# A change to a kernel

A Trainium2 kernel in Tile for eight cores. Each change is traced through the code before it is run; then its result is given, and at the end why.

## The reference

~~~python
import numpy as np
import jax
import jax.numpy as jnp
def _softmax(x, axis=-1):
    return jax.nn.softmax(x, axis=axis)
def _gelu(x):
    return jax.nn.gelu(x, approximate=True)
def _silu(x):
    return jax.nn.silu(x)
def _sigmoid(x):
    return jax.nn.sigmoid(x)
def _layernorm(x, axis=-1, eps=1e-05):
    m = jnp.mean(x, axis=axis, keepdims=True)
    v = jnp.var(x, axis=axis, keepdims=True)
    return (x - m) / jnp.sqrt(v + eps)
def _scatter_add(tgt, idx, src, axis=0):
    return tgt.at[idx].add(src)
def _segment_sum(src, seg, n):
    return jax.ops.segment_sum(src, seg, n)
kernel_name = 'mk_rec_standalone_d1_rec_r8_cd14e1'
def setup_float32(seed: int=0):
    np.random.seed(seed)
    _w = jnp.asarray
    def _rec_inputs():
        import jax
        import jax.numpy as jnp
        _rk = jax.random.key(0)
        r_F = -7.10856e-05 + 0.999911 * jax.random.normal(jax.random.fold_in(_rk, 1), (2048, 64, 128), jnp.float32)
        return r_F
    r_F = _rec_inputs()
    def _L0_rec_setup():
        import jax, jax.numpy as jnp
        import numpy as np
        B, NF, D = (1024, 64, 128)
        key = jax.random.key(0)
        k1, k2, k3, k4 = jax.random.split(key, 4)
        F = jax.random.normal(k1, (B, NF, D), dtype=jnp.float32)
        W = jax.random.normal(k2, (NF, NF, D), dtype=jnp.float32) * 0.05
        K_w = jax.random.normal(k3, (D, D), dtype=jnp.float32) * (1.0 / np.sqrt(D))
        Q_w = jax.random.normal(k4, (D, D), dtype=jnp.float32) * (1.0 / np.sqrt(D))
        return {'F': F, 'W': W, 'K_w': K_w, 'Q_w': Q_w}
    _L0_rec_all = _L0_rec_setup()
    _L0_rec_in = {k: v for k, v in _L0_rec_all.items() if k in ('W', 'K_w', 'Q_w')}
    del _L0_rec_all
    return {'r_F': r_F, 'L0_rec_W': _L0_rec_in['W'], 'L0_rec_K_w': _L0_rec_in['K_w'], 'L0_rec_Q_w': _L0_rec_in['Q_w']}
def reference_float32(r_F, L0_rec_W, L0_rec_K_w, L0_rec_Q_w):
    import jax
    import jax.numpy as jnp
    def _L0_rec_ref(F, W, K_w, Q_w):
        import jax, jax.numpy as jnp
        import numpy as np
        B, NF, D = (1024, 64, 128)
        Kf = jnp.einsum('bjd,ed->bje', F, K_w)
        S = jnp.einsum('bid,bjd->bij', F, Kf)
        out = jnp.einsum('bij,ijd->bid', S, W)
        out = out + jnp.einsum('bid,ed->bie', F, Q_w)
        return out
    y = _L0_rec_ref(r_F, L0_rec_W, L0_rec_K_w, L0_rec_Q_w)
    return y
_drawn_inputs = setup_float32
def setup_float32(seed=0):
    import zlib
    import numpy as np
    out = dict(_drawn_inputs(seed))
    spreads = {}
    factors = {}
    for name, (base, spread) in spreads.items():
        noise = np.random.default_rng([zlib.crc32(name.encode()), seed]).standard_normal(out[name].shape)
        drawn = base * np.exp(spread * noise) if base else spread * noise
        out[name] = jnp.asarray(drawn.astype(out[name].dtype))
    for name, factor in factors.items():
        out[name] = (out[name] * factor).astype(out[name].dtype)
    return out
def setup_inputs():
    return {k: jnp.asarray(v).astype(jnp.bfloat16) for k, v in setup_float32(0).items()}
def reference(**inputs):
    out = reference_float32(**{k: v.astype(jnp.float32) for k, v in inputs.items()})
    return jax.tree.map(lambda v: v.astype(jnp.bfloat16), out)
~~~

## The kernel

This version passes the check below.

~~~python
import contextlib
import numpy as np
from concourse import mybir
import concourse.bass as bass
from concourse.kernels.custom_comms.operand import get_peer_info
from concourse.libnrt import PhysicalAddress
from concourse.replica_groups import logical_to_physical_core_id
from concourse.masks import make_identity
BF = mybir.dt.bfloat16
F32 = mybir.dt.float32
ET = mybir.EngineType
NF, D = 64, 128
ROUNDS = [16, 16, 16] + [32] * 7
NE = 6
NR = len(ROUNDS)
STARTS = np.cumsum([0] + ROUNDS)[:-1].tolist()
EARLY = sum(ROUNDS[:NE])
LATE = sum(ROUNDS[NE:])
RU = 6
FBUFS = 3
UNITS = [(r, slice(t, t + 8)) for r, nb in enumerate(ROUNDS) for t in range(0, nb // 2, 8)]
def pieces(r, ts):
    return [slice(0, 4), slice(4, 8)] if r < 3 else [ts]
def input_shard_spec():
    return {}
def diag(ap, step, n):
    l = [list(x) for x in ap.ap]
    return bass.AP(ap.tensor, ap.offset, l[:2] + [[step, n]] + l[2:])
def rank_pa(arm, rank):
    logical = arm.logical - arm.logical % 8 + rank
    phys = logical_to_physical_core_id(logical, arm.node_id_4)
    return PhysicalAddress.from_phys(phys, node_id=arm.node_id_4)
def batch0(rank, r):
    if r < NE:
        return 8 * STARTS[r] + rank * ROUNDS[r]
    return 8 * EARLY + 7 * (STARTS[r] - EARLY) + (rank - 1) * ROUNDS[r]
def rows(x, b0, nb):
    return x[b0:b0 + nb].rearrange("b (h t) d -> (b h) t d", t=nb // 2)
def kernel(tc, ins, outs):
    nc = tc.nc
    F, W, Kw, Qw = ins["r_F"], ins["L0_rec_W"], ins["L0_rec_K_w"], ins["L0_rec_Q_w"]
    out = outs[0]
    with contextlib.ExitStack() as es:
        E = es.enter_context
        const = E(tc.sbuf_pool(name="const", bufs=1))
        opool = E(tc.sbuf_pool(name="opool", bufs=1))
        work = E(tc.sbuf_pool(name="work", bufs=1))
        loads = E(tc.sbuf_pool(name="loads", bufs=1))
        rpool = E(tc.sbuf_pool(name="rpool", bufs=1))
        psum = E(tc.psum_pool(name="psum", bufs=1))
        osb = [opool.tile([128, nb // 2, D], BF, name=f"o{r}") for r, nb in enumerate(ROUNDS)]
        recv = [rpool.tile([128, 7, 8, D], BF, name=f"recv{k}") for k in range(RU)]
        wt = [const.tile([128, 16, D], BF, name=f"wt{k}") for k in range(2)]
        wsh = [const.tile([128, 2, D], BF, name=f"wsh{k}") for k in range(2)]
        ksb = const.tile([128, D], BF, name="ksb")
        qsb = const.tile([128, D], BF, name="qsb")
        qT = const.tile([128, D], BF, name="qT")
        ident = const.tile([128, 128], BF, name="ident")
        warm = const.tile([128, 512], BF, name="warm")
        scr = const.tile([128, 8], BF, name="scr")
        fts = {}
        def f_tile(r):
            T = ROUNDS[r] // 2
            bufs = 3 if T == 8 else FBUFS
            fts[r] = loads.tile([128, T, D], BF, name=f"f{T}", tag=f"f{T}", bufs=bufs)
        n_first = sum(1 for nb in ROUNDS[:NE] if nb == 16)
        for r in range(NE):
            f_tile(r)
        pid = nc.scalar.partition_id()
        lsem = {r: tc.alloc_semaphore(f"ld{r}") for r in range(NE, NR)}
        def load_f(r):
            f_tile(r)
            n = ROUNDS[r]
            with tc.tile_critical(name=f"load{r}", done={(lsem[r], 16): [fts[r]]}):
                nc.scalar.dma_start(
                    out=fts[r][:], in_=rows(F[bass.ds(pid * n + batch0(0, r), n)], 0, n),
                    cond=(pid != 0), cond_hint=True).then_inc(lsem[r], 16)
        E(tc.manual_schedule())
        NU = len(UNITS)
        NC = NU - RU
        NP = sum(len(pieces(*u)) for u in UNITS)
        cc = E(tc.collective(replica_groups=[list(range(8))], shared_outs=[x[:] for x in recv] + [x[:] for x in wt],
                             sems=NP + NC + 3, alternate_barrier_sems=True))
        it = iter(cc.sems)
        rs = [[next(it) for _ in pieces(*u)] for u in UNITS]
        cs = [next(it) for _ in range(NC)]
        wsem = [next(it) for _ in range(2)]
        done = next(it)
        make_identity(nc, ident[:])
        nc.vector.memset(warm[:], 0.0)
        nc.gpsimd.dma_start(out=ksb[:], in_=Kw[:, :])
        nc.scalar.copy(scr[:], warm[:, 0:8])
        st = {nb: [const.tile([128, 32, 128], BF, name=f"st{nb}_{k}") for k in range(2)] for nb in (16, 32)}
        nc.vector.memset(st[16][0][:], 0.0)
        nc.gpsimd.memset(st[16][1][:], 0.0)
        for arm in tc.SwitchCoreId([ET.SP], n=128):
            me = arm.logical % 8
            nc.sync.dma_start(out=fts[0][:], in_=rows(F, batch0(me, 0), 16))
            for k in range(2):
                for h in range(2):
                    i0 = h * 32 + (me // 2) * 8 + k * 4 + (me % 2) * 2
                    last_shard = nc.sync.dma_start(out=wsh[k][h * 64:h * 64 + 64],
                                                   in_=W[i0:i0 + 2].rearrange("i j d -> j i d"))
            nc.sync.dma_start(out=qsb[:], in_=Qw[:, :])
            nc.sync.dma_start(out=fts[1][:], in_=rows(F, batch0(me, 1), ROUNDS[1]))
            for r in (2, 3):
                ld = nc.sync.dma_start(out=fts[r][:], in_=rows(F, batch0(me, r), ROUNDS[r]))
                tc.add_manual_dep(ld.ins, last_shard.ins.name, mybir.DependencyInfo(
                    mybir.DependencyClass.Sync, mybir.DependencyReason.DATA))
        for k in range(2):
            inc = cc.remote_dma_broadcast_einops(wt[k][:].rearrange("p (r u) d -> p r (u d)", r=8),
                                                 wsh[k][:].rearrange("p u d -> p (u d)"),
                                                 remote_sem=wsem[k], repeat="R p f -> S p R f")
            cc.wait_inc(wsem[k], inc, acquire=[wt[k][:]])
        nc.gpsimd.memset(st[32][0][:], 0.0)
        def evac(e, o, i):
            return nc.vector.tensor_copy(o, i) if e == 0 else nc.scalar.copy(o, i)
        pw = psum.tile([128, 512], F32, name="pw", tag="o1")
        def filler(n):
            for _ in range(n):
                nc.tensor.matmul(pw[:, 0:128], warm[:, 0:128], warm[:, 0:128], start=True, stop=True)
        ctx, left = {}, {}
        def begin(r):
            nb = ROUNDS[r]
            c = dict(nb=nb, T=nb // 2, nih=128 // nb, A=64 // nb, g={})
            c["ft"] = work.tile([128, nb, 64], BF, name="ft", tag="ft", bufs=3)
            c["ftc"] = c["ft"][:].rearrange("d b i -> d (b i)")
            c["ftf"] = c["ft"][:].rearrange("d b (h t) -> d (b h) t", t=c["T"])
            c["S"] = st[nb][sum(1 for x in ROUNDS[:r] if x == nb) % 2]
            ctx[r] = c
        def TR(r, k):
            c = ctx[r]
            if r == 0:
                for h in range(2):
                    p = psum.tile([128, 4, 128], BF, name="pft", tag=f"{('ft', 's')[h]}{k}")
                    for t in range(2):
                        nc.tensor.transpose(p[:, t, :], fts[r][:, k * 4 + h * 2 + t, :], ident[:])
                    t0 = k * 4 + h * 2
                    evac(h, c["ftf"][:, :, t0:t0 + 2].rearrange("d p t -> d t p"), p[:, 0:2])
                return
            p = psum.tile([128, 4, 128], BF, name="pft", tag=f"ft{k % 2}")
            for t in range(4):
                nc.tensor.transpose(p[:, t, :], fts[r][:, k * 4 + t, :], ident[:])
            evac(k % 2, c["ftf"][:, :, k * 4:k * 4 + 4].rearrange("d p t -> d t p"), p[:])
        def G(r, ch):
            c = ctx[r]
            pg = psum.tile([128, 512], F32, name="pg", tag=f"g{ch % 2}")
            nc.tensor.matmul(pg[:], ksb[:], c["ftc"][:, ch * 512:(ch + 1) * 512], start=True, stop=True)
            c["g"][ch] = work.tile([128, 512], BF, name="g", tag=f"g{ch % 2}", bufs=2)
            n = 256 if r == 0 else 512
            for h in range(512 // n):
                evac((ch + h) % 2 if r else h, c["g"][ch][:, h * n:(h + 1) * n], pg[:, h * n:(h + 1) * n])
        def SS(r, ch):
            c = ctx[r]
            A, T, nih, e, g = c["A"], c["T"], c["nih"], ch % 2, c["g"][ch]
            ps = psum.tile([128, 4, 128], F32, name="ps", tag=f"s{e}")
            for q in range(4):
                b = ch * 512 + q * 128
                nc.tensor.matmul(ps[:, q, :], c["ftc"][:, b:b + 128], g[:, q * 128:q * 128 + 128],
                                 start=(q == 0), stop=(q == 3))
            n = T // (2 if r == 0 else 1)
            for t0 in range(0, T, n):
                for bp in range(2):
                    for ihp in range(2):
                        hs = slice(ihp * 64, ihp * 64 + 64)
                        c0 = bp * 64 + ihp * 32
                        src = ps[bp * 64:bp * 64 + 64, :, c0:c0 + 32].rearrange(
                            "p q (a t) -> p q a t", a=A)[:, :, :, t0:t0 + n]
                        b0 = ch * 8 + bp
                        base = c["S"][hs, t0 * A:(t0 + n) * A:A].rearrange("p t (b h) -> p h b t", h=nih)[
                            :, ihp * A, b0:ch * 8 + 8:2]
                        evac(e, diag(base, 128 + 1, A), src)
        def O(r, k):
            c = ctx[r]
            A, T, S = c["A"], c["T"], c["S"]
            po = psum.tile([128, 4, 128], F32, name="po", tag=f"o{k % 2}")
            for t in range(4):
                for a in range(A):
                    x = a * T + k * 4 + t
                    nc.tensor.matmul(po[:, t, :], S[:, (k * 4 + t) * A + a, :], wt[(x >> 2) & 1][:, (x >> 3) * 4 + (x & 3), :], start=(t == 0 and a == 0), stop=False)
            for t in range(4):
                nc.tensor.matmul(po[:, t, :], c["ftf"][:, :, k * 4 + t], qT[:], start=False, stop=(t == 3))
            n = 2 if (r, k) == (0, 0) else 4
            for h in range(4 // n):
                left[r] = evac((k + h) % 2, osb[r][:, k * 4 + h * n:k * 4 + h * n + n, :], po[:, h * n:h * n + n])
        def C(r):
            return ROUNDS[r] // 8
        def run(items):
            for x in items:
                x[0](*x[1:])
        def load(r):
            if NE <= r < NR:
                load_f(r)
        def load_next():
            for arm in tc.SwitchCoreId([ET.SP], n=128):
                me = arm.logical % 8
                for r in range(4, NE):
                    ld = nc.sync.dma_start(out=fts[r][:], in_=rows(F, batch0(me, r), ROUNDS[r]))
                    if me:
                        tc.add_manual_dep(ld.ins, left[r - 4].ins.name, mybir.DependencyInfo(
                            mybir.DependencyClass.Sync, mybir.DependencyReason.DATA))
        def q_transpose():
            pq = psum.tile([128, 128], BF, name="pq", tag="g0")
            nc.tensor.transpose(pq[:], qsb[:], ident[:])
            nc.vector.tensor_copy(qT[:], pq[:])
        def zero(t):
            nc.vector.tensor_copy(t.rearrange("p (a b) d -> p a (b d)", b=4),
                                  warm[:].unsqueeze(1).to_broadcast([128, 4, 512]))
        run([(filler, 18), (begin, 0), (TR, 0, 0), (TR, 0, 1), (filler, 6),
             (G, 0, 0), (G, 0, 1), (filler, 4), (SS, 0, 0), (SS, 0, 1),
             (q_transpose,), (filler, 8), (O, 0, 0), (begin, 1), (TR, 1, 0), (TR, 1, 1), (O, 0, 1), (G, 1, 0), (G, 1, 1),
             (begin, 2), (TR, 2, 0), (TR, 2, 1), (SS, 1, 0), (SS, 1, 1), (zero, st[32][1][:, :16]), (G, 2, 0), (G, 2, 1),
             (O, 1, 0), (SS, 2, 0), (SS, 2, 1), (begin, 3), (TR, 3, 0), (TR, 3, 1), (zero, st[32][1][:, 16:]),
             (O, 1, 1), (load_next,), (TR, 3, 2), (TR, 3, 3), (O, 2, 0), (G, 3, 0), (G, 3, 1),
             (O, 2, 1), (SS, 3, 0), (SS, 3, 1), (G, 3, 2), (G, 3, 3), (begin, 4), (TR, 4, 0), (TR, 4, 1),
             (SS, 3, 2), (SS, 3, 3), (TR, 4, 2), (TR, 4, 3)])
        for r in range(3, NR):
            n1, n2 = r + 1 < NR, r + 2 < NR
            if n2:
                begin(r + 2)
            def opt(on, *items):
                if on:
                    run(items)
            O(r, 0)
            opt(n1, (G, r + 1, 0), (G, r + 1, 1))
            O(r, 1)
            opt(n1, (SS, r + 1, 0), (SS, r + 1, 1), (G, r + 1, 2), (G, r + 1, 3))
            opt(n2, (TR, r + 2, 0), (TR, r + 2, 1))
            O(r, 2)
            opt(n1, (SS, r + 1, 2), (SS, r + 1, 3))
            opt(n2, (TR, r + 2, 2), (TR, r + 2, 3))
            O(r, 3)
            load(r + 3)
        SP = nc.sync
        def store(r, q0, q1, buf, ts):
            nb, T, n = ROUNDS[r], ROUNDS[r] // 2, q1 - q0
            b0 = batch0(q0, r)
            dst = out[b0:b0 + n * nb].rearrange("(q b) (h t) d -> q (b h) t d", q=n, t=T)
            dst = dst.rearrange("q p t d -> p q t d")[:, :, ts]
            SP.dma_start(out=dst.rearrange("p q t d -> p q (t d)"), in_=buf.rearrange("p q t d -> p q (t d)"))
        for arm in tc.SwitchCoreId([ET.Pool, ET.SP], n=128):
            me = arm.logical % 8
            if me == 0:
                infos = [(rank_pa(arm, q), get_peer_info(arm.pa, rank_pa(arm, q)).peer_dma_mask) for q in range(1, 8)]
                tot = sum(bin(get_peer_info(pa, arm.pa).peer_dma_mask).count("1") for pa, _ in infos)
                cc.wait_entry_barrier(synchronizes=[x[:] for x in recv])
                def arrive(u):
                    r, ts = UNITS[u]
                    for sem, p in zip(rs[u], pieces(r, ts)):
                        cc.wait_inc(sem, tot, acquire=[recv[u % RU][:, :, p.start - ts.start:p.stop - ts.start]])
                for u in range(RU):
                    arrive(u)
                for u, (r, ts) in enumerate(UNITS):
                    buf = recv[u % RU]
                    if r < NE:
                        for p in pieces(r, ts):
                            store(r, 0, 1, osb[r][:, p].unsqueeze(1), p)
                    for p in pieces(r, ts):
                        step = max(1, 8 // (p.stop - p.start))
                        for q in range(1, 8, step):
                            q1 = min(q + step, 8)
                            store(r, q, q1, buf[:, q - 1:q1 - 1, p.start - ts.start:p.stop - ts.start], p)
                    if u < NC:
                        for pa, m in infos:
                            cc.remote_sem_update(cs[u], pid=pa.pnc, routing_id=pa.rid,
                                                 dma_engine_mask=m & -m, release=[buf[:]], local_sem=done)
                        arrive(u + RU)
                cc.wait_inc(done, 7 * NC, block_collective=True)
            else:
                dst = rank_pa(arm, 0)
                m = get_peer_info(arm.pa, dst).peer_dma_mask
                for u, (r, ts) in enumerate(UNITS):
                    if u >= RU:
                        cc.wait_inc(cs[u - RU], 1, block_collective=True)
                    for sem, p in zip(rs[u], pieces(r, ts)):
                        cc.remote_dma(recv[u % RU][:, me - 1, p.start - ts.start:p.stop - ts.start], osb[r][:, p],
                                      remote_sem=sem, pid=dst.pnc, routing_id=dst.rid, dma_engine_mask=m)
~~~

## The check

Each version is built for the chip and then run in the instruction-level simulator with its race detector on. The run must end, and the outputs must be finite and agree with the reference within bounds. A version can fail by a data race, a semaphore race, a deadlock, NaN or inf, wrong values, a read of memory that it has not written, or a refusal by the build. The simulator fills memory that was never written with NaN and refuses most reads of bytes that still belong to an earlier tile. Tile gives a tile its slot at its first write; tiles of one tag take their slots in the order in which the code first writes them, while other ready work may be reordered; a deadlock over slots is found when the kernel is built.

## Change 1, to the kernel above

~~~diff
--- before.py
+++ after.py
@@ -10,15 +10,19 @@
 F32 = mybir.dt.float32
 ET = mybir.EngineType
 NF, D = 64, 128
-ROUNDS = [16, 16, 16] + [32] * 7
-NE = 6
+ROUNDS = [16, 16, 16] + [32] * 7 + [16]
+NE = 4
 NR = len(ROUNDS)
-STARTS = np.cumsum([0] + ROUNDS)[:-1].tolist()
 EARLY = sum(ROUNDS[:NE])
-LATE = sum(ROUNDS[NE:])
 RU = 6
-FBUFS = 3
+FBUFS = 2
 UNITS = [(r, slice(t, t + 8)) for r, nb in enumerate(ROUNDS) for t in range(0, nb // 2, 8)]
+def ranks(r):
+    return range(8) if r < NE else range(4, 8) if r == NR - 1 else range(1, 8)
+def groups(r):
+    if r == 0:
+        return [[(1, 2), (6, 8)], [(2, 6)]]
+    return [[(max(1, ranks(r)[0]), 8)]]
 def pieces(r, ts):
     return [slice(0, 4), slice(4, 8)] if r < 3 else [ts]
 def input_shard_spec():
@@ -32,8 +36,10 @@
     return PhysicalAddress.from_phys(phys, node_id=arm.node_id_4)
 def batch0(rank, r):
     if r < NE:
-        return 8 * STARTS[r] + rank * ROUNDS[r]
-    return 8 * EARLY + 7 * (STARTS[r] - EARLY) + (rank - 1) * ROUNDS[r]
+        return 8 * sum(ROUNDS[:r]) + rank * ROUNDS[r]
+    if r == NR - 1:
+        return 8 * EARLY + (rank - 4) * ROUNDS[r]
+    return 8 * EARLY + 4 * ROUNDS[-1] + 7 * sum(ROUNDS[NE:r]) + (rank - 1) * ROUNDS[r]
 def rows(x, b0, nb):
     return x[b0:b0 + nb].rearrange("b (h t) d -> (b h) t d", t=nb // 2)
 def kernel(tc, ins, outs):
@@ -64,10 +70,10 @@
             bufs = 3 if T == 8 else FBUFS
             fts[r] = loads.tile([128, T, D], BF, name=f"f{T}", tag=f"f{T}", bufs=bufs)
         n_first = sum(1 for nb in ROUNDS[:NE] if nb == 16)
-        for r in range(NE):
+        for r in range(NE + 1):
             f_tile(r)
         pid = nc.scalar.partition_id()
-        lsem = {r: tc.alloc_semaphore(f"ld{r}") for r in range(NE, NR)}
+        lsem = {r: tc.alloc_semaphore(f"ld{r}") for r in range(NE + 1, NR)}
         def load_f(r):
             f_tile(r)
             n = ROUNDS[r]
@@ -78,11 +84,11 @@
         E(tc.manual_schedule())
         NU = len(UNITS)
         NC = NU - RU
-        NP = sum(len(pieces(*u)) for u in UNITS)
+        NP = sum(len(pieces(*u)) * len(groups(u[0])) for u in UNITS)
         cc = E(tc.collective(replica_groups=[list(range(8))], shared_outs=[x[:] for x in recv] + [x[:] for x in wt],
                              sems=NP + NC + 3, alternate_barrier_sems=True))
         it = iter(cc.sems)
-        rs = [[next(it) for _ in pieces(*u)] for u in UNITS]
+        rs = [[[next(it) for _ in groups(u[0])] for _ in pieces(*u)] for u in UNITS]
         cs = [next(it) for _ in range(NC)]
         wsem = [next(it) for _ in range(2)]
         done = next(it)
@@ -93,6 +99,9 @@
         st = {nb: [const.tile([128, 32, 128], BF, name=f"st{nb}_{k}") for k in range(2)] for nb in (16, 32)}
         nc.vector.memset(st[16][0][:], 0.0)
         nc.gpsimd.memset(st[16][1][:], 0.0)
+        def after(x, y):
+            tc.add_manual_dep(x.ins, y.ins.name, mybir.DependencyInfo(
+                mybir.DependencyClass.Sync, mybir.DependencyReason.DATA))
         for arm in tc.SwitchCoreId([ET.SP], n=128):
             me = arm.logical % 8
             nc.sync.dma_start(out=fts[0][:], in_=rows(F, batch0(me, 0), 16))
@@ -103,10 +112,7 @@
                                                    in_=W[i0:i0 + 2].rearrange("i j d -> j i d"))
             nc.sync.dma_start(out=qsb[:], in_=Qw[:, :])
             nc.sync.dma_start(out=fts[1][:], in_=rows(F, batch0(me, 1), ROUNDS[1]))
-            for r in (2, 3):
-                ld = nc.sync.dma_start(out=fts[r][:], in_=rows(F, batch0(me, r), ROUNDS[r]))
-                tc.add_manual_dep(ld.ins, last_shard.ins.name, mybir.DependencyInfo(
-                    mybir.DependencyClass.Sync, mybir.DependencyReason.DATA))
+            after(nc.sync.dma_start(out=fts[2][:], in_=rows(F, batch0(me, 2), ROUNDS[2])), last_shard)
         for k in range(2):
             inc = cc.remote_dma_broadcast_einops(wt[k][:].rearrange("p (r u) d -> p r (u d)", r=8),
                                                  wsh[k][:].rearrange("p u d -> p (u d)"),
@@ -189,16 +195,15 @@
             for x in items:
                 x[0](*x[1:])
         def load(r):
-            if NE <= r < NR:
+            if NE < r < NR:
                 load_f(r)
-        def load_next():
+        def load_next(r):
             for arm in tc.SwitchCoreId([ET.SP], n=128):
                 me = arm.logical % 8
-                for r in range(4, NE):
+                if me in ranks(r):
                     ld = nc.sync.dma_start(out=fts[r][:], in_=rows(F, batch0(me, r), ROUNDS[r]))
                     if me:
-                        tc.add_manual_dep(ld.ins, left[r - 4].ins.name, mybir.DependencyInfo(
-                            mybir.DependencyClass.Sync, mybir.DependencyReason.DATA))
+                        after(ld, left[r - 3])
         def q_transpose():
             pq = psum.tile([128, 128], BF, name="pq", tag="g0")
             nc.tensor.transpose(pq[:], qsb[:], ident[:])
@@ -208,28 +213,28 @@
                                   warm[:].unsqueeze(1).to_broadcast([128, 4, 512]))
         run([(filler, 18), (begin, 0), (TR, 0, 0), (TR, 0, 1), (filler, 6),
              (G, 0, 0), (G, 0, 1), (filler, 4), (SS, 0, 0), (SS, 0, 1),
-             (q_transpose,), (filler, 8), (O, 0, 0), (begin, 1), (TR, 1, 0), (TR, 1, 1), (O, 0, 1), (G, 1, 0), (G, 1, 1),
-             (begin, 2), (TR, 2, 0), (TR, 2, 1), (SS, 1, 0), (SS, 1, 1), (zero, st[32][1][:, :16]), (G, 2, 0), (G, 2, 1),
+             (q_transpose,), (filler, 8), (O, 0, 0), (begin, 1), (TR, 1, 0), (TR, 1, 1), (O, 0, 1), (load_next, 3),
+             (G, 1, 0), (G, 1, 1), (begin, 2), (TR, 2, 0), (TR, 2, 1), (SS, 1, 0), (SS, 1, 1),
+             (zero, st[32][1][:, :16]), (G, 2, 0), (G, 2, 1),
              (O, 1, 0), (SS, 2, 0), (SS, 2, 1), (begin, 3), (TR, 3, 0), (TR, 3, 1), (zero, st[32][1][:, 16:]),
-             (O, 1, 1), (load_next,), (TR, 3, 2), (TR, 3, 3), (O, 2, 0), (G, 3, 0), (G, 3, 1),
-             (O, 2, 1), (SS, 3, 0), (SS, 3, 1), (G, 3, 2), (G, 3, 3), (begin, 4), (TR, 4, 0), (TR, 4, 1),
+             (O, 1, 1), (zero, fts[4][:]), (load_next, 4), (TR, 3, 2), (TR, 3, 3), (O, 2, 0), (G, 3, 0), (G, 3, 1),
+             (load, 5), (O, 2, 1), (SS, 3, 0), (SS, 3, 1), (G, 3, 2), (G, 3, 3), (begin, 4), (TR, 4, 0), (TR, 4, 1),
              (SS, 3, 2), (SS, 3, 3), (TR, 4, 2), (TR, 4, 3)])
+        def has(f, r, k):
+            if r < NR and k < C(r):
+                f(r, k)
         for r in range(3, NR):
-            n1, n2 = r + 1 < NR, r + 2 < NR
-            if n2:
+            if r + 2 < NR:
                 begin(r + 2)
-            def opt(on, *items):
-                if on:
-                    run(items)
             O(r, 0)
-            opt(n1, (G, r + 1, 0), (G, r + 1, 1))
+            has(G, r + 1, 0), has(G, r + 1, 1)
             O(r, 1)
-            opt(n1, (SS, r + 1, 0), (SS, r + 1, 1), (G, r + 1, 2), (G, r + 1, 3))
-            opt(n2, (TR, r + 2, 0), (TR, r + 2, 1))
-            O(r, 2)
-            opt(n1, (SS, r + 1, 2), (SS, r + 1, 3))
-            opt(n2, (TR, r + 2, 2), (TR, r + 2, 3))
-            O(r, 3)
+            has(SS, r + 1, 0), has(SS, r + 1, 1), has(G, r + 1, 2), has(G, r + 1, 3)
+            has(TR, r + 2, 0), has(TR, r + 2, 1)
+            has(O, r, 2)
+            has(SS, r + 1, 2), has(SS, r + 1, 3)
+            has(TR, r + 2, 2), has(TR, r + 2, 3)
+            has(O, r, 3)
             load(r + 3)
         SP = nc.sync
         def store(r, q0, q1, buf, ts):
@@ -241,13 +246,16 @@
         for arm in tc.SwitchCoreId([ET.Pool, ET.SP], n=128):
             me = arm.logical % 8
             if me == 0:
-                infos = [(rank_pa(arm, q), get_peer_info(arm.pa, rank_pa(arm, q)).peer_dma_mask) for q in range(1, 8)]
-                tot = sum(bin(get_peer_info(pa, arm.pa).peer_dma_mask).count("1") for pa, _ in infos)
+                peers = {q: (rank_pa(arm, q), get_peer_info(arm.pa, rank_pa(arm, q)).peer_dma_mask) for q in range(1, 8)}
+                inc = {q: bin(get_peer_info(pa, arm.pa).peer_dma_mask).count("1") for q, (pa, _) in peers.items()}
                 cc.wait_entry_barrier(synchronizes=[x[:] for x in recv])
                 def arrive(u):
                     r, ts = UNITS[u]
-                    for sem, p in zip(rs[u], pieces(r, ts)):
-                        cc.wait_inc(sem, tot, acquire=[recv[u % RU][:, :, p.start - ts.start:p.stop - ts.start]])
+                    for k, p in enumerate(pieces(r, ts)):
+                        for g, sem in zip(groups(r), rs[u][k]):
+                            for q0, q1 in g:
+                                cc.wait_inc(sem, sum(inc[q] for q in range(q0, q1)), acquire=[recv[u % RU][:, q0 - 1:q1 - 1, p.start - ts.start:p.stop - ts.start]])
+                acks = 0
                 for u in range(RU):
                     arrive(u)
                 for u, (r, ts) in enumerate(UNITS):
@@ -257,21 +265,30 @@
                             store(r, 0, 1, osb[r][:, p].unsqueeze(1), p)
                     for p in pieces(r, ts):
                         step = max(1, 8 // (p.stop - p.start))
-                        for q in range(1, 8, step):
-                            q1 = min(q + step, 8)
-                            store(r, q, q1, buf[:, q - 1:q1 - 1, p.start - ts.start:p.stop - ts.start], p)
+                        for g in groups(r):
+                            for q0, q1 in g:
+                                for q in range(q0, q1, step):
+                                    e = min(q + step, q1)
+                                    store(r, q, e, buf[:, q - 1:e - 1, p.start - ts.start:p.stop - ts.start], p)
                     if u < NC:
-                        for pa, m in infos:
-                            cc.remote_sem_update(cs[u], pid=pa.pnc, routing_id=pa.rid,
-                                                 dma_engine_mask=m & -m, release=[buf[:]], local_sem=done)
+                        for q in ranks(UNITS[u + RU][0]):
+                            if q:
+                                pa, m = peers[q]
+                                cc.remote_sem_update(cs[u], pid=pa.pnc, routing_id=pa.rid,
+                                                     dma_engine_mask=m & -m, release=[buf[:]], local_sem=done)
+                                acks += 1
                         arrive(u + RU)
-                cc.wait_inc(done, 7 * NC, block_collective=True)
+                cc.wait_inc(done, acks, block_collective=True)
             else:
                 dst = rank_pa(arm, 0)
                 m = get_peer_info(arm.pa, dst).peer_dma_mask
                 for u, (r, ts) in enumerate(UNITS):
+                    if me not in ranks(r):
+                        continue
                     if u >= RU:
                         cc.wait_inc(cs[u - RU], 1, block_collective=True)
-                    for sem, p in zip(rs[u], pieces(r, ts)):
+                    which = [any(q0 <= me < q1 for q0, q1 in g) for g in groups(r)].index(True)
+                    for sems, p in zip(rs[u], pieces(r, ts)):
+                        sem = sems[which]
                         cc.remote_dma(recv[u % RU][:, me - 1, p.start - ts.start:p.stop - ts.start], osb[r][:, p],
                                       remote_sem=sem, pid=dst.pnc, routing_id=dst.rid, dma_engine_mask=m)
~~~

### Trace

1. Hunks in order.
- Constants: `ROUNDS` gains a last 16 (NR = 11), `NE` 6 to 4, `FBUFS` 3 to 2; `ranks` and `groups` are new.
- `batch0`: new batch map.
- `f_tile` for rounds 0 to 4; `lsem` for 5 to 10.
- `NP` and `rs` get a group level, so round 0 has two semaphores per piece.
- `after` helper; round 3's load leaves the first switch.
- `load_next(r)` handles one round, with an arm test.
- Schedule: `zero` on `fts[4]`, `load_next` 3 and 4, `load` 5; loop guards through `has`.
- Last switch: per-group waits, stores, counted acks, skipped ranks.

2. Does the batch map cover 2048 exactly? `EARLY` = 48 + 32 = 80, so rounds 0 to 3 take 640. Round 10 takes 640 + (rank-4)*16, to 704. Rounds 4 to 9 start at 704 + 224*(r-4) + (rank-1)*32; round 9, rank 7 ends at 704 + 1120 + 224 = 2048. Covered once. `load_f(10)` uses `batch0(0, 10)` = 576 plus pid*16: pid 4 gives 640, as `batch0` does; pids 1 to 3 read 592 to 639, in bounds, and send nothing.

3. Slots and space. Tag f16 has two slots: fts[3], fts[4], then 5, 6 and so on. First writes come as `(load_next, 3)`, `(zero, fts[4][:])`, `(load, 5)`, which is tag order. fts[5] reuses fts[3]; its last read is `(TR, 3, 3)`, written before `(load, 5)`. In the loop, trip r=3 loads 6 over fts[4], whose TRs end in the preamble; trip r=5 loads 8 over fts[6], transposed in trip 4; trip r=7 loads 10 into tag f8 over fts[0]; trips 8 and up load nothing (11 fails `NE < r < NR`). The ACT load waits only on transposes written earlier, so no cycle is printed. `osb` grows 2 KiB per partition and f16 shrinks by 4 KiB, so space falls.

4. Is fts[4] defined on core 0, which has no SP load since `me in ranks(4)` is false? `zero(fts[4][:])` rearranges [128,16,128] into [128,4,512] against `warm` broadcast to [128,4,512], a legal VectorE copy. It comes before the conditional load and `(TR, 4, 0)`. How the switch joins an arm without a DMA lies in unprinted lines. Core 0's later rounds read old slot contents, finite, and are never stored since `r < NE` guards its own stores.

5. Do the manual dependencies name existing instructions? `after(ld, left[r - 3])` takes left[0] after `(O, 0, 1)` and left[1] after `(O, 1, 1)`; both precede the call. left[0] comes from the ACT copy of O(0,1), which needs no load of round 3. No wait circle appears.

6. Round 10 compute: nb=16, T=8, A=4, C=2. Trip r=8 runs TR(10,0) and (10,1); trip 9 runs G and SS for chunks 0 and 1; trip 10 runs O(10,0), O(10,1), and `has` drops 2 and 3. Three earlier 16s make S = st[16][1], whose off-diagonal zeros and written positions match round 1. Every index stays within 8 t-slots and 1024 columns.

7. Semaphore totals: units are rounds 0 to 2 (u 0-2), rounds 3 to 9 in pairs (u 3-16), round 10 (u 17). NU=18, NC=12. NP = 4+2+2+14+1 = 23, so 23+12+3 = 38 are asked and 23+12+2+1 are drawn.

8. Acks. For u=0 the target is unit 6 (round 4, ranks 1-7); u=5 gives unit 11, seven; u=11 gives unit 17, ranks 4-7. The sum is 77 + 4 = 81, equal to the remote updates, so `done` balances. Sender rank 4 at u=17 waits on cs[11], sent once; ranks 1-3 skip it. Slot 5's former unit 11 is stored before its ack, which carries `release=[buf[:]]`.

9. Arrival for rounds 1 and later: `groups(1)` = [[(1, 8)]], one wait for the sum of inc[1..7], which needs every sender complete. Round 10 has [[(4, 8)]], one wait for ranks 4-7, exactly its senders. Those totals are unambiguous.

10. Arrival for round 0: `return [[(1, 2), (6, 8)], [(2, 6)]]`. Sender side: `which` gives ranks 1, 6 and 7 index 0, so all three increment `rs[0][k][0]`. Receiver side:
`for q0, q1 in g:` then `cc.wait_inc(sem, sum(inc[q] for q in range(q0, q1)), acquire=[recv[u % RU][:, q0 - 1:q1 - 1, ...]])`.
For group 0 and k=0, the first trip waits for inc[1] and acquires recv[0][:, 0:1]; the second waits for a further inc[6]+inc[7] and acquires recv[0][:, 5:7]. Can the first wait be met without rank 1? Give each sender c increments: the semaphore ends at 3c and the first wait asks for c. Rank 6 reaching c, or a mixture over the senders, meets it while rank 1's transfer is in flight. The three cores' sends are ordered by nothing printed; each starts after its own O(0,0).

11. Does a later line close that? The second wait completes the total 3c, and `for u in range(RU): arrive(u)` is written ahead of all stores, so stores may in fact start after the full count if the waits run on the storing queue. That could keep the values right, but the first wait still claims slice 0:1 on a count that ranks 6 and 7 can supply. The Trainium skill's page "DMA: Bandwidth & Descriptors" states that when two transfers in flight share one semaphore, an intermediate value does not tell whose bytes have landed. The same holds here for three senders. Piece k=1 repeats the pattern with `rs[0][1][0]`. Group 1, ranks 2-5, has one range and one total, so it closes.

12. Stores for round 0: step is 2 for four-wide pieces; (1,2) stores q=1, (6,8) stores 6-7, (2,6) stores 2-3 and 4-5. All seven slices appear, and adjacent ranks are contiguous in `batch0`. Nothing more fails here.

13. Weighing: batch map, slots, round 10 and ack counts close. Left are the unprinted join of the empty arm on core 0, and the partial wait of step 10. The partial wait is ambiguous on every schedule, because unordered increments from ranks 1, 6 and 7 feed one semaphore below its total. It is met at unit 0, the first arrival. A semaphore race report is the forecast, with a data race on recv[0][:, 0] as the nearest alternative.

Verdict before the run: it fails with a semaphore race (chance of passing: 10 in 100).

### Result

The version failed with a semaphore race.

~~~text
concourse.bass_interp.WorkerRaceCondition: Worker process crashed during simulation: 1 (exit code 1)
Worker 1 raised bass_rust.SemaphoreRace: SP (I-16986) waits for semaphore $107 collective_0_88 >= 16, which can be met by core 6 (I-2789) (incremented it to 8), core 7 (I-2822) (incremented it to 16) and also by core 1 (I-3163) (incremented it to 32): on hardware the wait may pass after either.
~~~

## Trying a fix

Step 10 found it. On `rs[0][k][0]` (reported: $107), SP's wait for 16 is the first range's `inc[1]`; cores 6 and 7 reach 8 and 16 before core 1 makes 32. One wait per group must claim the total, 32, and acquire both ranges.

~~~diff
--- before.py
+++ after.py
@@ -254,6 +254,6 @@
                     for k, p in enumerate(pieces(r, ts)):
                         for g, sem in zip(groups(r), rs[u][k]):
-                            for q0, q1 in g:
-                                cc.wait_inc(sem, sum(inc[q] for q in range(q0, q1)), acquire=[recv[u % RU][:, q0 - 1:q1 - 1, p.start - ts.start:p.stop - ts.start]])
+                            cc.wait_inc(sem, sum(inc[q] for q0, q1 in g for q in range(q0, q1)),
+                                        acquire=[recv[u % RU][:, q0 - 1:q1 - 1, p.start - ts.start:p.stop - ts.start] for q0, q1 in g])
                 acks = 0
                 for u in range(RU):
~~~

Every store of ranks 1, 6 or 7 in round 0 now waits for the full count of its semaphore, so no order of the three senders can meet it early. Groups with one range keep their totals, and no semaphore is added. The new risk is one acquire list with two slices of one tile. A hidden fault in core 0's zeroed round 4 or in round 10 is possible, but the counts recounted in the trace balance. Chance of passing: 86 in 100.

The patched version passed the check.

The run confirms that one count over both ranges removes the reported race; no other fault showed, and the patched version was not run on a chip. It cures the fault, with no send or semaphore changed. "One wait per group must claim the total" is too strong: a group, and so a semaphore, per range would do. The patch gives up storing `q=1` before cores 6 and 7 finish. No other group has two ranges.

## Why change 1 failed

A count on a semaphore proves a given sender's data only if no other senders can supply it. `cc.wait_inc` executes nothing by default: each later access waits for the count declared on the buffer it touches. The older kernel also let senders share a semaphore, but declared one count, `tot`, over all seven.

On a chip the failing version does harm: if cores 6 and 7 finish first, SP can store slice 0 before core 1's data is there (not run).

The trace in hindsight. Step 10 decided it, and its conclusion holds, but its numbers are false: "Give each sender c increments: the semaphore ends at 3c". Core 1 adds 16 and cores 6 and 7 add 8 each. "Rank 6 reaching c" is false too: core 6 alone gives 8, half of the first wait.

Step 11 repeats it in "completes the total 3c". Its "if the waits run on the storing queue" was a guess: the declaration of the larger count does not hold back a store that reads only the first range's slice.

The join for core 0's empty arm, left open in steps 4 and 13, stands unchanged in the patched version, so the check accepts it.

To carry over. When senders are regrouped onto shared semaphores, check that each wait counts every increment of that semaphore, except those ordered after the wait or after the increments that it counts, so that no other subset of the senders can supply the count.
